# A change to a kernel

A Trainium2 kernel in raw Bass. Each change is traced through the code before it is run; then its result is given, and at the end why.

## The inputs

The reference program's inputs, by name, type and shape:

~~~text
L0_attn_x: float32 [4, 512, 256]
L0_attn_W_K: float32 [16, 128, 256]
L0_attn_W_Q: float32 [16, 128, 256]
L0_attn_W_V: float32 [16, 128, 256]
L0_attn_W_O: float32 [256, 2048]
L0_ffn_down_w: float32 [256, 128]
L0_ffn_down_b: float32 [128]
L0_ffn_up_w: float32 [128, 256]
L0_ffn_up_b: float32 [256]
L0_ffn_router_w: float32 [256, 8]
L0_ffn_router_b: float32 [8]
L0_ffn_shared_w1: float32 [128, 128]
L0_ffn_shared_b1: float32 [128]
L0_ffn_shared_w2: float32 [128, 128]
L0_ffn_shared_b2: float32 [128]
L0_ffn_core_w: float32 [256, 256]
L0_ffn_core_b: float32 [256]
L0_ffn_e0_w1: float32 [128, 128]
L0_ffn_e0_b1: float32 [128]
L0_ffn_e0_w2: float32 [128, 128]
L0_ffn_e0_b2: float32 [128]
L0_ffn_e1_w1: float32 [128, 256]
L0_ffn_e1_b1: float32 [256]
L0_ffn_e1_w2: float32 [256, 128]
L0_ffn_e1_b2: float32 [128]
L0_ffn_e2_w1: float32 [128, 384]
L0_ffn_e2_b1: float32 [384]
L0_ffn_e2_w2: float32 [384, 128]
L0_ffn_e2_b2: float32 [128]
L0_ffn_e3_w1: float32 [128, 512]
L0_ffn_e3_b1: float32 [512]
L0_ffn_e3_w2: float32 [512, 128]
L0_ffn_e3_b2: float32 [128]
L0_ffn_e4_w1: float32 [128, 128]
L0_ffn_e4_b1: float32 [128]
L0_ffn_e4_w2: float32 [128, 128]
L0_ffn_e4_b2: float32 [128]
L0_ffn_e5_w1: float32 [128, 256]
L0_ffn_e5_b1: float32 [256]
L0_ffn_e5_w2: float32 [256, 128]
L0_ffn_e5_b2: float32 [128]
L0_ffn_e6_w1: float32 [128, 384]
L0_ffn_e6_b1: float32 [384]
L0_ffn_e6_w2: float32 [384, 128]
L0_ffn_e6_b2: float32 [128]
L0_ffn_e7_w1: float32 [128, 512]
L0_ffn_e7_b1: float32 [512]
L0_ffn_e7_w2: float32 [512, 128]
L0_ffn_e7_b2: float32 [128]
L0_c: float32 [4, 256]
L0_wmod: float32 [256, 1536]
~~~

## The kernel

This version passes the check below. Parts that the changes do not touch are left out, as marked.

~~~python
from contextlib import ExitStack
import concourse.bass as bass
from concourse import mybir
F32 = mybir.dt.float32
F32R = mybir.dt.float32r
U32 = mybir.dt.uint32
ALU = mybir.AluOpType
ACT = mybir.ActivationFunctionType
AX = mybir.AxisListType
B, S, D, H, DH = 4, 512, 256, 16, 128
NU = B * H
NG = 4
HID = [128, 256, 384, 512, 128, 256, 384, 512]
NC = sum(HID) // 128
EXPERT = [e for e, h in enumerate(HID) for _ in range(h // 128)]
LAG = 3
EULER = 2.718281828459045
WARM = 56
INV = 1.0 / float(DH) ** 0.5
BIG = 3.0e38
F_W1, F_DOWN, F_CORE, F_SH1, F_SH2, F_UP, F_RT = 0, 2560, 2816, 3328, 3456, 3584, 3840
F_END = 3856
W2_END = NC * 128
C_ID, C_MASK, C_EXM, C_IOTA, C_COST, C_RB, C_ONE, C_END = 0, 128, 640, 800, 808, 816, 824, 832
B_DOWN, B_SH1, B_B1, B_SH2, B_END = 0, 1, 2, 22, 23
P_OFF = [0, 128, 384, 768]
S_AT = [(1, 0), (2, 256), (1, 128), (0, 0)]
S_ORDER = [(1, [0, 2]), (0, [3]), (2, [1])]
T_OFF = [0, 512, 1024, 896]
T_AT = [0, 0, 0, 384]
T_COLS = {0: (0, 512), 1: (512, 1024), 2: (1024, 1280)}
T_ORDER = [(2, [2]), (1, [1, 3]), (0, [0])]
def unit(u):
    return u // 16, (u % 16) // 4, u % 4
def attention_plan():
    pre, post = {}, {}
    def put(where, i, *events):
        where.setdefault(i, []).extend(events)
    put(post, 0, ("mg",), ("ms",), ("d0",))
    for b in (1, 2, 3):
        put(post, 3 * b - 3, ("lnp", b))
        put(pre, 3 * b - 2, ("lnn", b))
        put(post, 3 * b - 2, ("h", b, 0))
        put(post, 3 * b - 2 + (b > 1), ("h", b, 1))
    for n in range(4, 16):
        put(pre, 16 * (n // 4 - 1) + 5 + 2 * (n % 4), ("wh", n))
    for n in range(16, 20):
        put(pre, 34 + n, ("wh", n))
    for b in range(3):
        put(post, 53 + 4 * b, ("x2", b))
        put(pre, 54 + 4 * b, ("x2n", b))
        put(post, 54 + 4 * b, ("h2", b, 0))
        put(post, 55 + 4 * b, ("h2", b, 1))
    for b in range(2):
        put(post, 56 + 4 * b, ("r", b))
        put(post, 57 + 4 * b, ("ra", b))
        put(post, 58 + 4 * b, ("rb", b))
        put(post, 59 + 4 * b, ("wt", b))
    put(pre, 62, ("wh", 20), ("wh", 21))
    plan = [("mod0",), ("lnp", 0), ("wh", 0), ("mod",), ("lnn", 0), ("wh", 1), ("wh", 2), ("b1",),
            ("h", 0, 0), ("h", 0, 1), ("q", 0), ("k", 0), ("S", 0), ("q", 1), ("k", 1), ("norm", 0), ("wh", 3),
            ("v", 0, 0), ("v", 0, 1), ("T", 0)]
    for i in range(NU):
        if i + 1 < NU:
            plan.append(("S", i + 1))
        if i + 2 < NU:
            plan += [("q", i + 2), ("k", i + 2)]
        if i + 1 < NU:
            plan.append(("norm", i + 1))
        if i >= 2:
            plan.append(("wo", i // 2 - 1, i % 2))
        plan += pre.get(i, [])
        plan.append(("z", i))
        if i + 2 < NU:
            plan.append(("v", i // 2 + 1, i % 2))
        plan += post.get(i, [])
        if i + 1 < NU:
            plan.append(("T", i + 1))
        if i + 2 == NU:
            plan.append(("dn", 0))
    return plan
def ffn_plan():
    last = NU // 2 - 1
    at = {(0, 1): [("wh", 22), ("wo", last, 0), ("wo", last, 1), ("wl", 0), ("wl", 1), ("wl", 2), ("wl", 3)],
          (0, 3): [("x2", 3)], (0, 5): [("x2n", 3)], (0, 6): [("h2", 3, 0)], (0, 7): [("h2", 3, 1)],
          (0, 9): [("hs", 0, 0)], (0, 11): [("gx", 0, 0), ("hs", 0, 1)], (0, 12): [("r", 2)], (0, 13): [("gx", 0, 1)],
          (0, 15): [("dn", 1)], (0, 17): [("ra", 2)], (0, 18): [("dta", 0)], (0, 19): [("dta", 1)],
          (0, 20): [("dta", 2), ("dt",)], (1, 1): [("rb", 2)], (1, 12): [("wt", 2), ("r", 3)],
          (1, 17): [("ra", 3)], (1, 20): [("rb", 3)], (2, 12): [("wt", 3)]}
    for t in range(1, B):
        at[t, 7] = [("D", t - 1), ("o", t - 1)]
        at[t, 9] = [("up", t - 1, 0)]
        at[t, 11] = [("up", t - 1, 1)]
        for j, ev in ((13, ("hs", t, 0)), (15, ("gx", t, 0)), (15, ("hs", t, 1)), (17, ("gx", t, 1))):
            at.setdefault((t, j), []).append(ev)
        if t + 1 < B:
            at.setdefault((t, 19), []).append(("dn", t + 1))
    chunks = B * (NC + 1)
    plan = []
    for n in range(chunks + LAG):
        if n < chunks:
            plan.append(("w1", n))
        if n >= LAG:
            plan.append(("w2", n - LAG))
        plan += at.get(divmod(n, NC + 1), [])
        if n >= LAG and EXP_OF(n - LAG) != EXP_OF(n - LAG + 1):
            t, e = EXP_OF(n - LAG)
            plan.append(("acc", t, e))
            if e and 8 * t + e + 3 < 8 * B:
                plan.append(("wl", 8 * t + e + 3))
    plan += [("D", B - 1), ("o", B - 1), ("up", B - 1, 0), ("up", B - 1, 1)]
    return plan
def EXP_OF(n):
    t, j = divmod(n, NC + 1)
    return t, (0 if j == 0 else 1 + EXPERT[j - 1])
MISC = {"h": True, "q": True, "k": True, "v": True, "z": True, "wo": False, "h2": True, "r": False,
        "dn": True, "up": False, "wt": False, "D": False, "mg": False, "ms": False, "dt": False}
def build(nc, x, ct, wmod, wat, wfa, wfb, cst, bcol, b2, ub, cb, out, scr, scw):
    plan = attention_plan() + ffn_plan()
    use, rd = {}, {}
    for ev in plan:
        if ev[0] in MISC:
# ... lines 123 to 133 left out
    for ev in plan:
        if ev[0] in ("h", "h2"):
            wo_before[ev] = sum(1 for w in plan[:plan.index(ev)] if w[0] == "wo")
    with ExitStack() as ctx:
        def sb(name, cols, dt=F32, parts=128):
            return ctx.enter_context(nc.sbuf_tensor(name, [parts, cols], dt))
        def sem(name):
            return ctx.enter_context(nc.semaphore(name))
        hh, hl = sb("hh", 4096, F32R), sb("hl", 4096, F32R)
        W = [sb("W0", 8192, F32R), sb("W1", 8192, F32R)]
        X = sb("X", 4096)
        tmp = sb("tmp", 1024)
        fb = sb("fb", 1024)
        stage = sb("stage", 2048)
        cc = sb("cc", C_END)
        gab = sb("gab", 2048)
        bc = sb("bc", B_END)
        rows = sb("rows", 128 + 1024, parts=8)
        oub = sb("oub", 256)
        modt = sb("modt", 32)
        sil = sb("sil", 32)
        mv = sb("mv", 8 + 24)
        rs = sb("rs", 16)
        sm = sb("sm", 4)
# ... lines 158 to 160 left out
        rt = sb("rt", 256)
# ... lines 162 to 164 left out
        Dz = sb("Dz", 128, mybir.dt.bfloat16)
        Dm = sb("Dm", 128, parts=8)
        g0z = sb("g0z", 320, F32R)
        with ExitStack() as att:
            def sa(name, cols, dt=F32):
                return att.enter_context(nc.sbuf_tensor(name, [128, cols], dt))
# ... lines 171 to 174 left out
            PB = sa("PB", 1280)
        Gr = sb("Gr", 4096, F32R)
        ur = sb("ur", 2048, F32R)
        gxh, gxl = sb("gxh", 2048, F32R), sb("gxl", 2048, F32R)
        oh, ol = sb("oh", 512, F32R), sb("ol", 512, F32R)
        prod = sb("prod", 1024)
        G32 = sb("G32", 1024)
        u0 = sb("u0", 512)
        PS = [ctx.enter_context(nc.psum_tensor(f"S{n}", [128, 512], F32)) for n in range(3)]
        PT = [ctx.enter_context(nc.psum_tensor(f"T{n}", [128, 512], F32)) for n in range(2)] + [PS[2]]
        M = [ctx.enter_context(nc.psum_tensor(f"M{n}", [128, 512], F32)) for n in range(3)]
# ... lines 186 to 188 left out
        s_ct, s_wm, s_wm2, s_c, s_b, s_bc, s_g = (sem(n) for n in ("s_ct", "s_wm", "s_wm2", "s_c", "s_b", "s_bc", "s_g"))
# ... lines 190 to 192 left out
        mf, mh, me = sem("mf"), sem("mh"), sem("me")
        s_S, s_M, s_E, s_N, s_T = (sem(n) for n in ("s_S", "s_M", "s_E", "s_N", "s_T"))
        s_ph, s_pl = sem("s_ph"), sem("s_pl")
        s_v, s_a, s_mh = sem("s_v"), sem("s_a"), sem("s_mh")
        s_ve, s_r0, s_xn = sem("s_ve"), sem("s_r0"), sem("s_xn")
        s_lg, s_le, s_wg = sem("s_lg"), sem("s_le"), sem("s_wg")
        s_f1, s_gh, s_gl, s_o, s_ac = (sem(n) for n in ("s_f1", "s_gh", "s_gl", "s_o", "s_ac"))
        s_y, s_hs, s_xg, s_xl = (sem(n) for n in ("s_y", "s_hs", "s_xg", "s_xl"))
        s_g0, s_gz, s_dt, s_dc = (sem(n) for n in ("s_g0", "s_gz", "s_dt", "s_dc"))
        s_z = sem("s_z")
        s_pa, s_oc = sem("s_pa"), sem("s_oc")
        s_ws = [sem(f"s_ws{t}") for t in range(B)]
        s_wb = [sem(f"s_wb{n}") for n in range(4)]
        s_fin, s_out = sem("s_fin"), sem("s_out")
        def bank(ev):
            return M[use[ev] % 3]
        def hT(b, k):
            s = slice(b * 1024 + k * 512, b * 1024 + k * 512 + 512)
            return hh[:, s], hl[:, s]
        def hTc(b, k, c):
            s = slice(b * 1024 + k * 512 + c * 128, b * 1024 + k * 512 + c * 128 + 128)
            return hh[:, s], hl[:, s]
        def wt(slot, at, n):
            return W[slot][:, at:at + n], W[slot][:, 4096 + at:4096 + at + n]
        def zs(h):
            return zt[:, h * 1024:h * 1024 + 512], zt[:, h * 1024 + 512:h * 1024 + 1024]
        def u_at(t):
            o = (t % 2) * 1024
            return ur[:, o:o + 512], ur[:, o + 512:o + 1024]
        def gx_at(t, k):
            o = (t % 2) * 1024 + k * 512
            return gxh[:, o:o + 512], gxl[:, o:o + 512]
        def u32(t):
            return stage[:, 512:1024] if t else u0[:]
        def acc_at(t):
            return stage[:, 1024 + (t % 2) * 512:1536 + (t % 2) * 512]
        def Gs(n):
            o = (n % 4) * 1024
            return Gr[:, o:o + 512], Gr[:, o + 512:o + 1024]
        def wb_at(i):
            o = (i % 2) * 512
            return (gab if i % 4 < 2 else tmp)[:, o:o + 512]
        def wT(t):
            return rows[0:8, 128 + (t % 2) * 512:640 + (t % 2) * 512]
        def xn_at(ev):
            return stage[:, 0:1024] if ev[:2] in (("h2", 3), ("x2n", 3)) else tmp[:]
        def lane(pair, a, n):
            return pair[0][:, a:a + n], pair[1][:, a:a + n]
        def piece(n):
            if n < 16:
                return wat[n // 4][:, (n % 4) * 1024:(n % 4) * 1024 + 1024], (n // 4) % 2, (n % 4) * 1024, 1024
            if n < 20:
                a = (n - 16) * 1024
                w = min(1024, F_END - a)
                return wfa[:, a:a + w], 0, a, w
            a = (n - 20) * 1024
            w = min(1024, W2_END - a)
            return wfb[:, a:a + w], 1, a, w
        def piece_after(n):
            if n < 8:
                return None
            if n < 20:
                return ("wo", 8 * (n // 4) - 9, 1)
            return ("v", NU // 2 - 1, 1)
        block = ctx.enter_context(nc.Block())
        @block.sync
        def _(sp):
            def load(n):
                src, _, _, w = piece(n)
                sp.dma_start(stage[:, (n % 2) * 1024:(n % 2) * 1024 + w], src).then_inc(s_st[n % 2], 16)
            def load_x(b):
                sp.dma_start(X[:, b * 1024:b * 1024 + 1024], x[:, b * 1024:b * 1024 + 1024]).then_inc(s_x[b], 16)
            load_x(0)
            load(0)
            sp.dma_start(cc[:], cst).then_inc(s_c, 16)
            load(1)
            sp.dma_start(X[:, 2048:4096], wmod[:, 1024:3072]).then_inc(s_wm2, 16)
            load_x(1)
            for ev in plan:
                if ev[0] == "ms":
                    sp.wait_ge(mf, use[ev] + 1)
                    load_x(2)
                    load_x(3)
                elif ev[0] == "wh":
                    n = ev[1]
                    if n + 2 < 23:
                        sp.wait_ge(s_wl, n) if n else sp.wait_ge(s_wd, 1)
                        load(n + 2)
                elif ev[0] == "wt":
                    t = ev[1]
                    sp.wait_ge(me, use[ev] + 1)
                    sp.dma_start(scw[8 * t:8 * t + 8, :], wT(t)).then_inc(s_ws[t], 16)
                elif ev[0] == "wl":
                    i = ev[1]
                    sp.wait_ge(s_ws[i // 8], 16)
                    if i < 2:
                        sp.wait_ge(me, use[("wo", NU // 2 - 1, 1)] + 1)
                    elif i < 4:
                        sp.wait_ge(mf, use[("h2", 2, 1)] + 1)
                    else:
                        sp.wait_ge(s_ac, acc_no[divmod(i - 4, 8)[0], (i - 4) % 8 + 1] + 1)
                    sp.dma_start(wb_at(i), scw[i:i + 1, :].broadcast_to([128, 512])).then_inc(s_wb[i % 4], 16)
                elif ev[0] == "up" and ev[2] == 1:
                    t = ev[1]
                    sp.wait_ge(s_fin, 2 * t + 2)
                    sp.dma_start(out[:, t * 1024:t * 1024 + 1024],
                                 X[:, t * 1024:t * 1024 + 1024]).then_inc(s_out, 16)
            sp.wait_ge(s_out, 16 * B)
        @block.gpsimd
        def _(pool):
            pool.memset(rs[:, 12:16], -0.5).then_inc(s_mh, 1)
            pool.memset(ebase[:], float(EULER)).then_inc(s_mh, 1)
            pool.dma_start(bc[:], bcol).then_inc(s_bc, 16)
            pool.dma_start(rows[:, 0:128], b2).then_inc(s_b, 16)
            pool.dma_start(oub[:], ub.broadcast_to([128, 256])).then_inc(s_b, 16)
            pool.dma_start(gab[:, 0:256], cb.broadcast_to([128, 256])).then_inc(s_b, 16)
            ln_no = 0
            pool_chain = 0
            for ev in plan:
                if ev[0] in ("lnp", "x2"):
                    if ln_no == 0:
# ... lines 314 to 317 left out
                if ev[0] == "mg":
# ... lines 319 to 321 left out
                    pool.wait_ge(s_gd, 32)
                    flat = scr.rearrange("(o a) b n -> o (a b n)", o=1)
                    pool.dma_start(gab[:], flat.broadcast_to([128, 2048])).then_inc(s_g, 16)
                if ev[0] == "acc" and ev[2] > 0:
                    _, t, e = ev
                    i = 8 * t + e - 1
                    pool.wait_ge(s_ac, acc_no[(t, e)] + 1)
                    pool.wait_ge(s_pa, i) if i else None
                    pool.tensor_tensor(acc_at(t), acc_at(t), prod[:, (i % 2) * 512:(i % 2) * 512 + 512],
                                       ALU.add).then_inc(s_pa, 1)
                if ev[0] in ("r", "ra"):
                    pool.wait_ge(s_lg, 2 * ev[1] + (1 if ev[0] == "r" else 2))
                    dst, src = (rt[:, 64:96], rt[:, 32:64]) if ev[0] == "r" else (rt[:, 168:172], rt[:, 160:164])
                    w = 32 if ev[0] == "r" else 4
                    pool.tensor_tensor(dst, ebase[:, 0:w], src, ALU.pow).then_inc(s_le, 1)
                if ev[0] == "wh" and ev[1] >= 1:
                    n = ev[1]
# ... lines 339 to 343 left out
                if ev[0] == "wo":
# ... lines 345 to 349 left out
                    pool.tensor_tensor(X[:, a:a + 512], X[:, a:a + 512], fb[:, c2 * 512:c2 * 512 + 512],
                                       ALU.add).then_inc(s_y, 1)
                if ev[0] == "hs":
                    _, t, k = ev
                    pool.wait_ge(me, use[("h2", t, 1)] + 1)
                    pool.wait_ge(mf, use[("h2", 3, 1)] + 1)
                    a, l = hT(t, k)
                    pool.wait_ge(s_xg, 2 * t + k)
                    pool.tensor_tensor(stage[:, 0:512], a.bitcast(F32), l.bitcast(F32), ALU.add).then_inc(s_hs, 1)
                if ev[0] == "up":
                    _, t, c = ev
                    f = fb[:, c * 512:c * 512 + 512].rearrange("p (a n) -> p a n", a=2)
                    g = gab[:, 1024 + t * 256:1280 + t * 256].rearrange("p (a n) -> p a n", a=1)
                    y = X[:, t * 1024 + c * 512:t * 1024 + c * 512 + 512].rearrange("p (a n) -> p a n", a=2)
                    pool.wait_ge(me, use[ev] + 1)
                    pool.tensor_tensor(f, f, g.broadcast_to([128, 2, 256]), ALU.mult).then_inc(s_a, 1)
                    pool_chain += 1
                    pool.wait_ge(s_a, pool_chain)
                    pool.tensor_tensor(y, y, f, ALU.add).then_inc(s_fin, 1)
        @block.scalar
        def _(act):
            act.dma_start(sil[:, 0:8], ct).then_inc(s_ct, 16)
            act.dma_start(PB[:, 0:1024], wmod[:, 0:1024]).then_inc(s_wm, 16)
            def exps(u, ns):
                for n in ns:
                    bk, chunks = S_ORDER[n]
                    act.wait_ge(s_M, 3 * u + n + 1)
                    if u > 0 and n == 0:
                        act.wait_ge(s_N, u)
                    for i in chunks:
                        w = 128 * (i + 1)
                        a = S_AT[i][1]
                        ins = act.activation(PB[:, P_OFF[i]:P_OFF[i] + w], PS[bk][:, a:a + w], ACT.Exp,
                                             bias=nb[:, i:i + 1], scale=-1.0, accum_out=sm[:, i:i + 1])
                    ins.then_inc(s_E, 1)
            for ev in plan:
                kind = ev[0]
                if kind == "mod0":
                    act.wait_ge(s_ct, 16)
                    act.activation(sil[:, 8:16], sil[:, 0:8], ACT.Exp, scale=-1.0).then_inc(s_sil, 1)
                elif kind == "b1":
                    act.wait_ge(s_bc, 16)
                    act.activation(g0[:, 0:20], bc[:, B_B1:B_B1 + 20], ACT.Gelu).then_inc(s_g0, 1)
                    act.activation(sil[:, 24:32], sil[:, 0:8], ACT.Exp)
                elif kind == "wh":
                    n = ev[1]
                    _, slot, a, w = piece(n)
                    act.wait_ge(s_st[n % 2], 16 * (n // 2 + 1))
                    if piece_after(n):
                        act.wait_ge(mf, use[piece_after(n)] + 1)
                    act.copy(wt(slot, a, w)[0], stage[:, (n % 2) * 1024:(n % 2) * 1024 + w]).then_inc(s_wh, 1)
                elif kind in ("h", "h2"):
                    _, b, k = ev
# ... lines 403 to 464 left out
        def _(pe):
            def mm3(o, lhs, rhs, start, stop, **kw):
                pe.matmul(o, lhs[0], rhs[0], start=start, stop=False, **kw)
                pe.matmul(o, lhs[0], rhs[1], start=False, stop=False, **kw)
                return pe.matmul(o, lhs[1], rhs[0], start=False, stop=stop, **kw)
            pe.wait_ge(s_z, 1)
            for _ in range(WARM):
                pe.matmul(M[0][:, 0:128], Dz[:], Dz[:], start=True, stop=True)
            ln_no = 0
            for ev in plan:
                kind = ev[0]
                if kind in MISC:
                    m = use[ev]
                    o = bank(ev)
                    if m >= 3:
                        pe.wait_ge(me, m - 2)
                if kind == "mod":
                    pe.wait_ge(s_wm, 16)
                    pe.wait_ge(s_sil, 2)
                    wm = PB[:, 0:1024].rearrange("p (k n) -> p k n", k=2)
# ... lines 485 to 487 left out
                            ins = pe.matmul(PS[0][:, 4 * n:4 * n + 4], wm[:, k, 128 * n:128 * n + 128], sl[:, k, :],
                                            start=(k == 0), stop=(k == 1))
                    ins.then_inc(s_mod, 1)
                elif kind == "mg":
                    pe.wait_ge(s_wm2, 16)
                    wm = X[:, 2048:4096].rearrange("p (k n) -> p k n", k=2)
                    for k in range(2):
# ... lines 495 to 502 left out
                elif kind in ("h", "h2"):
                    _, b, k = ev
                    if k == 0:
                        pe.wait_ge(s_xn, ln_no + 1)
                        ln_no += 1
                    if m == 0:
                        pe.wait_ge(s_c, 16)
                    for c in range(4):
                        ins = pe.transpose(o[:, 128 * c:128 * c + 128],
                                           xn_at(ev)[:, 256 * c + 128 * k:256 * c + 128 * k + 128], ident)
# ... lines 513 to 612 left out
                elif kind == "w2":
                    n = ev[1]
                    t, j = divmod(n, NC + 1)
                    X_ = acc_no[EXP_OF(n)]
# ... lines 617 to 653 left out
                elif kind == "D":
                    t = ev[1]
                    pe.wait_ge(me, use[("wt", t)] + 1)
                    if t == 0:
                        pe.wait_ge(me, use[("dt",)] + 1)
                    pe.matmul(o[:], Dm[0:8, :], wT(t), start=True, stop=True).then_inc(mf, 1)
                elif kind == "up":
                    _, t, c2 = ev
                    pe.wait_ge(s_oc, t + 1)
                    pe.wait_ge(s_xl, 2 * t + 2)
                    for c in range(2):
# ... lines 665 to 673 left out
        def _(v):
            chain = [0]
            s_l = ctx.enter_context(nc.semaphore("s_l"))
            def link(ins):
                chain[0] += 1
                ins.then_inc(s_l, 1)
                v.wait_ge(s_l, chain[0])
            def bcast(ap, shape):
                return ap.broadcast_to(shape)
            def per(ap):
                return bcast(ap.rearrange("p (a n) -> p a n", n=1), [128, 4, 8])
            def stats(src, parts=4):
                for c in range(parts):
                    ins = v.bn_stats(mv[:, 8 + 6 * c:14 + 6 * c], src[:, 256 * c:256 * c + 256])
                link(ins)
                for c in range(parts):
                    ins = v.bn_aggr(mv[:, 2 * c:2 * c + 2], mv[:, 8 + 6 * c:14 + 6 * c])
                link(ins)
                v.tensor_scalar(rs[:, 0:4], mv[:, 1:8:2], 1e-5, None, ALU.add).then_inc(s_ve, 1)
            def normal(n, src, dst, parts=4):
                v.wait_ge(s_r0, n + 1)
                for c in range(parts):
                    ins = v.tensor_scalar(dst[:, 256 * c:256 * c + 256], src[:, 256 * c:256 * c + 256],
                                          mv[:, 2 * c:2 * c + 1], rs[:, 4 + c:5 + c], ALU.subtract, ALU.mult)
                ins.then_inc(s_xn, 1)
            def silu():
                v.wait_ge(s_ct, 16)
                v.wait_ge(s_sil, 1)
                link(v.tensor_scalar(sil[:, 16:24], sil[:, 8:16], 1.0, None, ALU.add))
                link(v.reciprocal(sil[:, 16:24], sil[:, 16:24]))
                v.tensor_tensor(sil[:, 16:24], sil[:, 16:24], sil[:, 0:8], ALU.mult).then_inc(s_sil, 1)
# ... lines 705 to 709 left out
            for ev in plan:
# ... lines 711 to 774 left out
                elif kind in ("q", "k", "v", "z"):
# ... lines 776 to 784 left out
                    else:
                        hi, lo = zs(ev[1] % 4)
                    v.tensor_tensor(lo, bank(ev)[:], hi.bitcast(F32), ALU.subtract).then_inc(me, 1)
                elif kind == "S":
                    u = ev[1]
                    if u > 0:
                        v.wait_ge(s_E, 3 * u)
                    for n, (bk, chunks) in enumerate(S_ORDER):
                        v.wait_ge(s_S, 3 * u + n + 1)
                        for i in chunks:
                            a, w = S_AT[i][1], 128 * (i + 1)
# ... lines 796 to 829 left out
                elif kind == "r":
                    b = ev[1]
                    v.wait_ge(mf, use[ev] + 1)
                    L = rt[:, 0:32]
# ... lines 834 to 836 left out
                    v.tensor_tensor(L3, bank(ev)[:, 0:32].rearrange("p (a n) -> p a n", a=4),
                                    bcast(rb, [128, 4, 8]), ALU.add).then_inc(me, 1)
                    v.wait_ge(me, use[ev] + 1)
                    link(v.tensor_tensor(L3, L3, bcast(co, [128, 4, 8]), ALU.subtract))
# ... lines 841 to 843 left out
                    v.tensor_tensor(e0.rearrange("p (a n) -> p a n", a=4), L3, per(mx), ALU.subtract)\
                     .then_inc(s_lg, 1)
                elif kind == "ra":
                    v.wait_ge(s_le, 2 * r_no + 1)
                    mx = rt[:, 96:100]
                    pr = rt[:, 64:96]
                    pr3 = pr.rearrange("p (a n) -> p a n", a=4)
# ... lines 851 to 862 left out
                    v.tensor_tensor(rt[:, 160:164], rt[:, 129:160:8], rt[:, 128:160:8], ALU.subtract)\
                     .then_inc(s_lg, 1)
                elif kind == "rb":
                    b = ev[1]
                    v.wait_ge(s_le, 2 * r_no + 2)
                    idx = rt[:, 0:32]
                    io = cc[:, C_IOTA:C_IOTA + 8].rearrange("p (a n) -> p a n", a=1)
                    ee, ga_, gb_ = rt[:, 168:172], rt[:, 172:176], rt[:, 176:180]
# ... lines 871 to 902 left out
                elif kind == "wt":
# ... lines 904 to 906 left out
                    elif ev[1] >= 2:
                        v.wait_ge(s_ws[ev[1] - 2], 16)
                        v.wait_ge(mf, use[("D", ev[1] - 2)] + 1)
                    v.tensor_copy(wT(ev[1]), bank(ev)[0:8, :]).then_inc(me, 1)
                elif kind == "D":
                    t = ev[1]
                    v.wait_ge(s_pa, 8 * t + 8)
                    v.wait_ge(mf, use[ev] + 1)
                    v.tensor_tensor(acc_at(t), acc_at(t), bank(ev)[:], ALU.add).then_inc(me, 1)
                elif kind == "acc":
                    _, t, e = ev
                    n = acc_no[(t, e)]
                    v.wait_ge(s_o, n + 1)
                    if e == 0:
                        if t == 0:
                            v.wait_ge(s_wl, 21)
                        if t >= 2:
                            v.wait_ge(s_oc, t - 1)
                        v.tensor_scalar(acc_at(t), PT[n % 2][:], 0.1, bc[:, B_SH2:B_SH2 + 1], ALU.mult,
                                        ALU.add).then_inc(s_ac, 1)
                    else:
                        i = 8 * t + e - 1
                        v.wait_ge(s_wb[i % 4], 16 * (i // 4 + 1))
                        if i >= 2:
                            v.wait_ge(s_pa, i - 1)
                        v.tensor_tensor(prod[:, (i % 2) * 512:(i % 2) * 512 + 512], PT[n % 2][:], wb_at(i),
                                        ALU.mult).then_inc(s_ac, 1)
                elif kind == "o":
                    t = ev[1]
                    v.wait_ge(me, use[("D", t)] + 1)
                    if t:
                        v.wait_ge(mf, use[("up", t - 1, 1)] + 1)
                    link(v.tensor_copy(oh[:], acc_at(t)))
                    v.tensor_tensor(ol[:], acc_at(t), oh[:].bitcast(F32), ALU.subtract).then_inc(s_oc, 1)
                elif kind == "dn":
                    v.wait_ge(mh, rd[ev] + 1)
# ... lines 943 to 961 left out
                elif kind == "up":
                    _, t, c2 = ev
                    v.wait_ge(mf, use[ev] + 1)
                    if t:
                        v.wait_ge(s_fin, 2 * t - 1 + c2)
                    f = fb[:, 512 * c2:512 * c2 + 512].rearrange("p (a n) -> p a n", a=2)
                    ob = oub[:].rearrange("p (a n) -> p a n", a=1)
                    v.tensor_tensor(f, bank(ev)[:].rearrange("p (a n) -> p a n", a=2), bcast(ob, [128, 2, 256]),
                                    ALU.add).then_inc(me, 1)
def kernel(**inputs):
    import numpy as np
    import concourse.bacc as bacc
    from concourse.bass_utils import run_bass_kernel_spmd
    A = {k: np.asarray(v) for k, v in inputs.items()}
    f = "L0_ffn_"
    def rowsplit(w):
        k = w.shape[0] // 128
        return w.reshape(k, 128, -1).transpose(1, 0, 2).reshape(128, -1)
    def perhead(w):
        return w.reshape(4, 4, 128, 2, 128).transpose(0, 4, 3, 1, 2).reshape(4, 128, 1024)
    wo = A["L0_attn_W_O"].reshape(256, 4, 4, 128).transpose(1, 3, 2, 0).reshape(4, 128, 1024)
    wat = np.concatenate([perhead(A["L0_attn_W_Q"]), perhead(A["L0_attn_W_K"]), perhead(A["L0_attn_W_V"]), wo], 2)
    wfa = np.concatenate([A[f"{f}e{e}_w1"] for e in range(8)] +
                         [rowsplit(A[f + "down_w"]), rowsplit(A[f + "core_w"]), A[f + "shared_w1"],
                          A[f + "shared_w2"], A[f + "up_w"], rowsplit(A[f + "router_w"])], 1)
    wfb = np.concatenate([rowsplit(A[f"{f}e{e}_w2"]) for e in range(8)], 1)
    b1 = np.concatenate([A[f"{f}e{e}_b1"].reshape(-1, 128).T for e in range(8)], 1)
    bcol = np.concatenate([A[f + "down_b"][:, None], A[f + "shared_b1"][:, None], b1,
                           A[f + "shared_b2"][:, None]], 1)
    b2 = np.stack([A[f"{f}e{e}_b2"] for e in range(8)])
    cst = np.zeros((128, C_END), np.float32)
    cst[:, C_ID:C_ID + 128] = np.eye(128)
    cst[:, C_MASK + 384:C_MASK + 512] = np.where(np.tril(np.ones((128, 128))) > 0, 0, -1e10)
    for c, e in enumerate(EXPERT):
        cst[:, C_EXM + 8 * c:C_EXM + 8 * c + 8] = np.arange(8) != e
    cst[:, C_IOTA:C_IOTA + 8] = np.arange(8)
    cst[:, C_COST:C_COST + 8] = np.float32(1e-7) * (np.array(HID, np.float32) * 256)
    cst[:, C_ONE:C_ONE + 8] = 1
    cst[:, C_RB:C_RB + 8] = A[f + "router_b"][None]
    wm = A["L0_wmod"]
    wm = np.concatenate([wm[:, 0:768], wm[:, 1280:1536], wm[:, 768:1280]], 1)
    ins = {
        "x": rowsplit(A["L0_attn_x"].reshape(2048, 256)),
        "ct": rowsplit(np.ascontiguousarray(A["L0_c"].T)),
        "wmod": np.concatenate([rowsplit(wm[:, 0:512]), rowsplit(wm[:, 512:])], 1),
        "wat": wat, "wfa": wfa, "wfb": wfb, "cst": cst, "bcol": bcol, "b2": b2,
        "ub": A[f + "up_b"][None], "cb": A[f + "core_b"][None],
    }
    nc = bacc.Bacc("TRN2", target_bir_lowering=False, num_devices=1)
    arrays, aps = {}, {}
    for name, a in ins.items():
        arrays["in_" + name] = np.ascontiguousarray(a)
        aps[name] = nc.dram_tensor("in_" + name, a.shape, F32, kind="ExternalInput").ap()
    out = nc.dram_tensor("out_0", (128, 4096), F32, kind="ExternalOutput").ap()
    scr = nc.dram_tensor("scr", (2, 4, 256), F32, kind="Internal").ap()
    scw = nc.dram_tensor("scw", (8 * B, 512), F32, kind="Internal").ap()
    build(nc, **aps, out=out, scr=scr, scw=scw)
    r = run_bass_kernel_spmd(nc, [arrays], core_ids=[0])
    y = np.asarray(r.results[0]["out_0"])
    return y.reshape(128, 16, 256).transpose(1, 0, 2).reshape(4, 512, 256)
~~~

## The check

Each version is built for the chip and then run in the instruction-level simulator with its race detector on. The run must end, and the outputs must be finite and agree with the reference within bounds. A version can fail by a data race, a semaphore race, a deadlock, NaN or inf, wrong values, a read of memory that it has not written, or a refusal by the build. The simulator fills memory that was never written with NaN and refuses most reads of bytes that still belong to an earlier tile. The race detector takes semaphore waits and drains, with what follows from them, as order. Queue order serves between TensorE's matmuls and transposes, except in the row-tile case below; on another engine it does not order a compute instruction's write after an earlier compute instruction's read, whatever the distance. It also counts as data races, when nothing orders them, two engines on one PSUM bank and 32-partition quadrant, reads included; two matmuls from different row tiles of one tiling mode into one bank and quadrant; and two Pool instructions in which different Q7 cores both read or both write the same 16 partitions, the cores being counted from each operand's start partition. A wait on an engine's compute instruction covers its earlier compute instructions. Most reads of SBUF or PSUM bytes last written under another tensor's name are refused, padding included.

## Change 1, to the kernel above

~~~diff
--- before.py
+++ after.py
@@ -15,7 +15,7 @@
 EXPERT = [e for e, h in enumerate(HID) for _ in range(h // 128)]
 LAG = 3
 EULER = 2.718281828459045
-WARM = 56
+WARM = 56, 4, 24
 INV = 1.0 / float(DH) ** 0.5
 BIG = 3.0e38
 F_W1, F_DOWN, F_CORE, F_SH1, F_SH2, F_UP, F_RT = 0, 2560, 2816, 3328, 3456, 3584, 3840
@@ -52,13 +52,13 @@
         put(post, 54 + 4 * b, ("h2", b, 0))
         put(post, 55 + 4 * b, ("h2", b, 1))
     for b in range(2):
-        put(post, 56 + 4 * b, ("r", b))
+        put(post, 56 + 4 * b, ("r", b), *[("rp", b, c) for c in range(4)])
         put(post, 57 + 4 * b, ("ra", b))
         put(post, 58 + 4 * b, ("rb", b))
         put(post, 59 + 4 * b, ("wt", b))
     put(pre, 62, ("wh", 20), ("wh", 21))
-    plan = [("mod0",), ("lnp", 0), ("wh", 0), ("mod",), ("lnn", 0), ("wh", 1), ("wh", 2), ("b1",),
-            ("h", 0, 0), ("h", 0, 1), ("q", 0), ("k", 0), ("S", 0), ("q", 1), ("k", 1), ("norm", 0), ("wh", 3),
+    plan = [("b1",), ("mod0",), ("lnp", 0), ("wh", 0), ("wh", 1), ("lnn", 0), ("mod",),
+            ("h", 0, 0), ("h", 0, 1), ("wh", 2), ("q", 0), ("k", 0), ("S", 0), ("q", 1), ("k", 1), ("norm", 0), ("wh", 3),
             ("v", 0, 0), ("v", 0, 1), ("T", 0)]
     for i in range(NU):
         if i + 1 < NU:
@@ -73,9 +73,9 @@
         plan.append(("z", i))
         if i + 2 < NU:
             plan.append(("v", i // 2 + 1, i % 2))
-        plan += post.get(i, [])
         if i + 1 < NU:
             plan.append(("T", i + 1))
+        plan += post.get(i, [])
         if i + 2 == NU:
             plan.append(("dn", 0))
     return plan
@@ -83,18 +83,28 @@
     last = NU // 2 - 1
     at = {(0, 1): [("wh", 22), ("wo", last, 0), ("wo", last, 1), ("wl", 0), ("wl", 1), ("wl", 2), ("wl", 3)],
           (0, 3): [("x2", 3)], (0, 5): [("x2n", 3)], (0, 6): [("h2", 3, 0)], (0, 7): [("h2", 3, 1)],
-          (0, 9): [("hs", 0, 0)], (0, 11): [("gx", 0, 0), ("hs", 0, 1)], (0, 12): [("r", 2)], (0, 13): [("gx", 0, 1)],
-          (0, 15): [("dn", 1)], (0, 17): [("ra", 2)], (0, 18): [("dta", 0)], (0, 19): [("dta", 1)],
-          (0, 20): [("dta", 2), ("dt",)], (1, 1): [("rb", 2)], (1, 12): [("wt", 2), ("r", 3)],
-          (1, 17): [("ra", 3)], (1, 20): [("rb", 3)], (2, 12): [("wt", 3)]}
+          (0, 9): [("hs", 0, 0)], (0, 11): [("gx", 0, 0), ("hs", 0, 1)], (0, 13): [("gx", 0, 1)],
+          (0, 14): [("r", 2)], (0, 15): [("dn", 1)], (0, 18): [("dta", 0)], (0, 19): [("dta", 1)],
+          (0, 20): [("dta", 2), ("dt",)], (1, 6): [("D", 0)], (1, 12): [("wt", 2)], (1, 14): [("r", 3)],
+          (2, 12): [("wt", 3)]}
+    def put(t, j, *events):
+        at.setdefault((t, j), []).extend(events)
+    for t in range(2):
+        for c in range(4):
+            put(t, 16 + c, ("rp", t + 2, c))
+        put(t + 1, 1, ("ra", t + 2))
+        put(t + 1, 3, ("rb", t + 2))
     for t in range(1, B):
-        at[t, 7] = [("D", t - 1), ("o", t - 1)]
-        at[t, 9] = [("up", t - 1, 0)]
-        at[t, 11] = [("up", t - 1, 1)]
-        for j, ev in ((13, ("hs", t, 0)), (15, ("gx", t, 0)), (15, ("hs", t, 1)), (17, ("gx", t, 1))):
-            at.setdefault((t, j), []).append(ev)
+        put(t, 2, ("D", t), ("xb", t - 1))
+        put(t, 6, ("o", t - 1))
+        put(t, 8, ("up", t - 1, 0))
+        put(t, 10, ("up", t - 1, 1))
+        put(t, 11, ("hs", t, 0))
+        put(t, 13, ("gx", t, 0), ("hs", t, 1))
+        put(t, 15, ("gx", t, 1))
         if t + 1 < B:
-            at.setdefault((t, 19), []).append(("dn", t + 1))
+            put(t, 17, ("dn", t + 1))
+    put(B - 1, 18, ("xb", B - 1))
     chunks = B * (NC + 1)
     plan = []
     for n in range(chunks + LAG):
@@ -108,13 +118,14 @@
             plan.append(("acc", t, e))
             if e and 8 * t + e + 3 < 8 * B:
                 plan.append(("wl", 8 * t + e + 3))
-    plan += [("D", B - 1), ("o", B - 1), ("up", B - 1, 0), ("up", B - 1, 1)]
+    plan += [("o", B - 1), ("up", B - 1, 0), ("up", B - 1, 1)]
     return plan
 def EXP_OF(n):
     t, j = divmod(n, NC + 1)
     return t, (0 if j == 0 else 1 + EXPERT[j - 1])
 MISC = {"h": True, "q": True, "k": True, "v": True, "z": True, "wo": False, "h2": True, "r": False,
         "dn": True, "up": False, "wt": False, "D": False, "mg": False, "ms": False, "dt": False}
+OWN = [("acc", B - 1, 8)]
 def build(nc, x, ct, wmod, wat, wfa, wfb, cst, bcol, b2, ub, cb, out, scr, scw):
     plan = attention_plan() + ffn_plan()
     use, rd = {}, {}
@@ -151,7 +162,7 @@
         rows = sb("rows", 128 + 1024, parts=8)
         oub = sb("oub", 256)
         modt = sb("modt", 32)
-        sil = sb("sil", 32)
+        sil = sb("sil", 24)
         mv = sb("mv", 8 + 24)
         rs = sb("rs", 16)
         sm = sb("sm", 4)
@@ -178,6 +189,7 @@
         gxh, gxl = sb("gxh", 2048, F32R), sb("gxl", 2048, F32R)
         oh, ol = sb("oh", 512, F32R), sb("ol", 512, F32R)
         prod = sb("prod", 1024)
+        gob = sb("gob", 256)
         G32 = sb("G32", 1024)
         u0 = sb("u0", 512)
         PS = [ctx.enter_context(nc.psum_tensor(f"S{n}", [128, 512], F32)) for n in range(3)]
@@ -200,6 +212,8 @@
         s_y, s_hs, s_xg, s_xl = (sem(n) for n in ("s_y", "s_hs", "s_xg", "s_xl"))
         s_g0, s_gz, s_dt, s_dc = (sem(n) for n in ("s_g0", "s_gz", "s_dt", "s_dc"))
         s_z = sem("s_z")
+        s_xb = sem("s_xb")
+        s_id = sem("s_id")
         s_pa, s_oc = sem("s_pa"), sem("s_oc")
         s_ws = [sem(f"s_ws{t}") for t in range(B)]
         s_wb = [sem(f"s_wb{n}") for n in range(4)]
@@ -264,8 +278,9 @@
                 sp.dma_start(X[:, b * 1024:b * 1024 + 1024], x[:, b * 1024:b * 1024 + 1024]).then_inc(s_x[b], 16)
             load_x(0)
             load(0)
-            sp.dma_start(cc[:], cst).then_inc(s_c, 16)
+            sp.dma_start(cc[:, 0:128], cst[:, 0:128]).then_inc(s_id, 16)
             load(1)
+            sp.dma_start(cc[:, 128:], cst[:, 128:]).then_inc(s_c, 16)
             sp.dma_start(X[:, 2048:4096], wmod[:, 1024:3072]).then_inc(s_wm2, 16)
             load_x(1)
             for ev in plan:
@@ -292,12 +307,12 @@
                     else:
                         sp.wait_ge(s_ac, acc_no[divmod(i - 4, 8)[0], (i - 4) % 8 + 1] + 1)
                     sp.dma_start(wb_at(i), scw[i:i + 1, :].broadcast_to([128, 512])).then_inc(s_wb[i % 4], 16)
-                elif ev[0] == "up" and ev[2] == 1:
-                    t = ev[1]
-                    sp.wait_ge(s_fin, 2 * t + 2)
-                    sp.dma_start(out[:, t * 1024:t * 1024 + 1024],
-                                 X[:, t * 1024:t * 1024 + 1024]).then_inc(s_out, 16)
-            sp.wait_ge(s_out, 16 * B)
+                elif ev[0] == "up" and (ev[2] == 1 or ev[1] == B - 1):
+                    _, t, c = ev
+                    sp.wait_ge(s_fin, 2 * t + c + 1)
+                    s = slice(t * 1024 + 512 * c * (t == B - 1), t * 1024 + 512 * (c + 1))
+                    sp.dma_start(out[:, s], X[:, s]).then_inc(s_out, 16)
+            sp.wait_ge(s_out, 16 * (B + 1))
         @block.gpsimd
         def _(pool):
             pool.memset(rs[:, 12:16], -0.5).then_inc(s_mh, 1)
@@ -307,7 +322,6 @@
             pool.dma_start(oub[:], ub.broadcast_to([128, 256])).then_inc(s_b, 16)
             pool.dma_start(gab[:, 0:256], cb.broadcast_to([128, 256])).then_inc(s_b, 16)
             ln_no = 0
-            pool_chain = 0
             for ev in plan:
                 if ev[0] in ("lnp", "x2"):
                     if ln_no == 0:
@@ -322,17 +336,19 @@
                     pool.wait_ge(s_gd, 32)
                     flat = scr.rearrange("(o a) b n -> o (a b n)", o=1)
                     pool.dma_start(gab[:], flat.broadcast_to([128, 2048])).then_inc(s_g, 16)
-                if ev[0] == "acc" and ev[2] > 0:
+                if ev[0] == "acc" and ev[2] > 0 and ev not in OWN:
                     _, t, e = ev
                     i = 8 * t + e - 1
                     pool.wait_ge(s_ac, acc_no[(t, e)] + 1)
                     pool.wait_ge(s_pa, i) if i else None
                     pool.tensor_tensor(acc_at(t), acc_at(t), prod[:, (i % 2) * 512:(i % 2) * 512 + 512],
                                        ALU.add).then_inc(s_pa, 1)
-                if ev[0] in ("r", "ra"):
-                    pool.wait_ge(s_lg, 2 * ev[1] + (1 if ev[0] == "r" else 2))
-                    dst, src = (rt[:, 64:96], rt[:, 32:64]) if ev[0] == "r" else (rt[:, 168:172], rt[:, 160:164])
-                    w = 32 if ev[0] == "r" else 4
+                if ev[0] in ("rp", "ra"):
+                    pool.wait_ge(s_lg, 2 * ev[1] + (1 if ev[0] == "rp" else 2))
+                    if ev[0] == "rp":
+                        w, dst, src = 8, rt[:, 64 + 8 * ev[2]:72 + 8 * ev[2]], rt[:, 32 + 8 * ev[2]:40 + 8 * ev[2]]
+                    else:
+                        w, dst, src = 4, rt[:, 168:172], rt[:, 160:164]
                     pool.tensor_tensor(dst, ebase[:, 0:w], src, ALU.pow).then_inc(s_le, 1)
                 if ev[0] == "wh" and ev[1] >= 1:
                     n = ev[1]
@@ -356,16 +372,24 @@
                     a, l = hT(t, k)
                     pool.wait_ge(s_xg, 2 * t + k)
                     pool.tensor_tensor(stage[:, 0:512], a.bitcast(F32), l.bitcast(F32), ALU.add).then_inc(s_hs, 1)
-                if ev[0] == "up":
+                if ev[0] == "xb":
+                    t = ev[1]
+                    g = gab[:, 1024 + t * 256:1280 + t * 256]
+                    if t:
+                        pool.wait_ge(s_xb, 2 * t)
+                    pool.wait_ge(s_xn, B + t + 1)
+                    pool.wait_ge(s_g, 16)
+                    pool.tensor_tensor(gob[:], oub[:], g, ALU.mult).then_inc(s_xb, 1)
+                    pool.wait_ge(s_xb, 2 * t + 1)
+                    y = X[:, t * 1024:t * 1024 + 1024].rearrange("p (a n) -> p a n", a=4)
+                    gg = gob[:].rearrange("p (a n) -> p a n", a=1)
+                    pool.tensor_tensor(y, y, gg.broadcast_to([128, 4, 256]), ALU.add).then_inc(s_xb, 1)
+                if ev[0] == "up" and ev[1] < B - 1:
                     _, t, c = ev
-                    f = fb[:, c * 512:c * 512 + 512].rearrange("p (a n) -> p a n", a=2)
-                    g = gab[:, 1024 + t * 256:1280 + t * 256].rearrange("p (a n) -> p a n", a=1)
-                    y = X[:, t * 1024 + c * 512:t * 1024 + c * 512 + 512].rearrange("p (a n) -> p a n", a=2)
+                    y = X[:, t * 1024 + c * 512:t * 1024 + c * 512 + 512]
+                    pool.wait_ge(s_xb, 2 * t + 2)
                     pool.wait_ge(me, use[ev] + 1)
-                    pool.tensor_tensor(f, f, g.broadcast_to([128, 2, 256]), ALU.mult).then_inc(s_a, 1)
-                    pool_chain += 1
-                    pool.wait_ge(s_a, pool_chain)
-                    pool.tensor_tensor(y, y, f, ALU.add).then_inc(s_fin, 1)
+                    pool.tensor_tensor(y, y, fb[:, c * 512:c * 512 + 512], ALU.add).then_inc(s_fin, 1)
         @block.scalar
         def _(act):
             act.dma_start(sil[:, 0:8], ct).then_inc(s_ct, 16)
@@ -390,7 +414,6 @@
                 elif kind == "b1":
                     act.wait_ge(s_bc, 16)
                     act.activation(g0[:, 0:20], bc[:, B_B1:B_B1 + 20], ACT.Gelu).then_inc(s_g0, 1)
-                    act.activation(sil[:, 24:32], sil[:, 0:8], ACT.Exp)
                 elif kind == "wh":
                     n = ev[1]
                     _, slot, a, w = piece(n)
@@ -468,8 +491,10 @@
                 pe.matmul(o, lhs[0], rhs[1], start=False, stop=False, **kw)
                 return pe.matmul(o, lhs[1], rhs[0], start=False, stop=stop, **kw)
             pe.wait_ge(s_z, 1)
-            for _ in range(WARM):
-                pe.matmul(M[0][:, 0:128], Dz[:], Dz[:], start=True, stop=True)
+            def warm(n):
+                for _ in range(n):
+                    pe.matmul(PT[0][:, 0:128], Dz[:], Dz[:], start=True, stop=True)
+            warm(WARM[0])
             ln_no = 0
             for ev in plan:
                 kind = ev[0]
@@ -478,7 +503,9 @@
                     o = bank(ev)
                     if m >= 3:
                         pe.wait_ge(me, m - 2)
-                if kind == "mod":
+                if kind == "wh" and ev[1] == 2:
+                    warm(WARM[2])
+                elif kind == "mod":
                     pe.wait_ge(s_wm, 16)
                     pe.wait_ge(s_sil, 2)
                     wm = PB[:, 0:1024].rearrange("p (k n) -> p k n", k=2)
@@ -488,6 +515,7 @@
                             ins = pe.matmul(PS[0][:, 4 * n:4 * n + 4], wm[:, k, 128 * n:128 * n + 128], sl[:, k, :],
                                             start=(k == 0), stop=(k == 1))
                     ins.then_inc(s_mod, 1)
+                    warm(WARM[1])
                 elif kind == "mg":
                     pe.wait_ge(s_wm2, 16)
                     wm = X[:, 2048:4096].rearrange("p (k n) -> p k n", k=2)
@@ -506,7 +534,7 @@
                         pe.wait_ge(s_xn, ln_no + 1)
                         ln_no += 1
                     if m == 0:
-                        pe.wait_ge(s_c, 16)
+                        pe.wait_ge(s_id, 16)
                     for c in range(4):
                         ins = pe.transpose(o[:, 128 * c:128 * c + 128],
                                            xn_at(ev)[:, 256 * c + 128 * k:256 * c + 128 * k + 128], ident)
@@ -654,8 +682,7 @@
                 elif kind == "D":
                     t = ev[1]
                     pe.wait_ge(me, use[("wt", t)] + 1)
-                    if t == 0:
-                        pe.wait_ge(me, use[("dt",)] + 1)
+                    pe.wait_ge(me, use[("dt",)] + 1)
                     pe.matmul(o[:], Dm[0:8, :], wT(t), start=True, stop=True).then_inc(mf, 1)
                 elif kind == "up":
                     _, t, c2 = ev
@@ -789,6 +816,8 @@
                     u = ev[1]
                     if u > 0:
                         v.wait_ge(s_E, 3 * u)
+                    else:
+                        v.wait_ge(s_c, 16)
                     for n, (bk, chunks) in enumerate(S_ORDER):
                         v.wait_ge(s_S, 3 * u + n + 1)
                         for i in chunks:
@@ -844,7 +873,7 @@
                     v.tensor_tensor(e0.rearrange("p (a n) -> p a n", a=4), L3, per(mx), ALU.subtract)\
                      .then_inc(s_lg, 1)
                 elif kind == "ra":
-                    v.wait_ge(s_le, 2 * r_no + 1)
+                    v.wait_ge(s_le, 5 * r_no + 4)
                     mx = rt[:, 96:100]
                     pr = rt[:, 64:96]
                     pr3 = pr.rearrange("p (a n) -> p a n", a=4)
@@ -864,7 +893,7 @@
                      .then_inc(s_lg, 1)
                 elif kind == "rb":
                     b = ev[1]
-                    v.wait_ge(s_le, 2 * r_no + 2)
+                    v.wait_ge(s_le, 5 * r_no + 5)
                     idx = rt[:, 0:32]
                     io = cc[:, C_IOTA:C_IOTA + 8].rearrange("p (a n) -> p a n", a=1)
                     ee, ga_, gb_ = rt[:, 168:172], rt[:, 172:176], rt[:, 176:180]
@@ -910,9 +939,15 @@
                     v.tensor_copy(wT(ev[1]), bank(ev)[0:8, :]).then_inc(me, 1)
                 elif kind == "D":
                     t = ev[1]
-                    v.wait_ge(s_pa, 8 * t + 8)
-                    v.wait_ge(mf, use[ev] + 1)
-                    v.tensor_tensor(acc_at(t), acc_at(t), bank(ev)[:], ALU.add).then_inc(me, 1)
+                    if t == 0:
+                        v.wait_ge(s_pa, 8)
+                        v.wait_ge(mf, use[ev] + 1)
+                        v.tensor_tensor(acc_at(t), acc_at(t), bank(ev)[:], ALU.add).then_inc(me, 1)
+                    else:
+                        v.wait_ge(mf, use[ev] + 1)
+                        if t >= 2:
+                            v.wait_ge(s_oc, t - 1)
+                        v.tensor_scalar(acc_at(t), bank(ev)[:], bc[:, B_SH2:B_SH2 + 1], None, ALU.add).then_inc(me, 1)
                 elif kind == "acc":
                     _, t, e = ev
                     n = acc_no[(t, e)]
@@ -920,10 +955,12 @@
                     if e == 0:
                         if t == 0:
                             v.wait_ge(s_wl, 21)
-                        if t >= 2:
-                            v.wait_ge(s_oc, t - 1)
-                        v.tensor_scalar(acc_at(t), PT[n % 2][:], 0.1, bc[:, B_SH2:B_SH2 + 1], ALU.mult,
-                                        ALU.add).then_inc(s_ac, 1)
+                            v.tensor_scalar(acc_at(t), PT[n % 2][:], 0.1, bc[:, B_SH2:B_SH2 + 1], ALU.mult,
+                                            ALU.add).then_inc(s_ac, 1)
+                        else:
+                            v.wait_ge(me, use[("D", t)] + 1)
+                            v.scalar_tensor_tensor(out=acc_at(t), in0=PT[n % 2][:], scalar=0.1, in1=acc_at(t),
+                                                   op0=ALU.mult, op1=ALU.add).then_inc(s_ac, 1)
                     else:
                         i = 8 * t + e - 1
                         v.wait_ge(s_wb[i % 4], 16 * (i // 4 + 1))
@@ -931,10 +968,18 @@
                             v.wait_ge(s_pa, i - 1)
                         v.tensor_tensor(prod[:, (i % 2) * 512:(i % 2) * 512 + 512], PT[n % 2][:], wb_at(i),
                                         ALU.mult).then_inc(s_ac, 1)
+                        if ev in OWN:
+                            v.wait_ge(s_ac, n + 1)
+                            v.wait_ge(s_pa, i)
+                            link(v.tensor_tensor(acc_at(t), acc_at(t), prod[:, (i % 2) * 512:(i % 2) * 512 + 512],
+                                                 ALU.add))
                 elif kind == "o":
                     t = ev[1]
-                    v.wait_ge(me, use[("D", t)] + 1)
-                    if t:
+                    if t == 0:
+                        v.wait_ge(me, use[("D", t)] + 1)
+                    else:
+                        if t < B - 1:
+                            v.wait_ge(s_pa, 8 * t + 8)
                         v.wait_ge(mf, use[("up", t - 1, 1)] + 1)
                     link(v.tensor_copy(oh[:], acc_at(t)))
                     v.tensor_tensor(ol[:], acc_at(t), oh[:].bitcast(F32), ALU.subtract).then_inc(s_oc, 1)
@@ -964,10 +1009,16 @@
                     v.wait_ge(mf, use[ev] + 1)
                     if t:
                         v.wait_ge(s_fin, 2 * t - 1 + c2)
-                    f = fb[:, 512 * c2:512 * c2 + 512].rearrange("p (a n) -> p a n", a=2)
-                    ob = oub[:].rearrange("p (a n) -> p a n", a=1)
-                    v.tensor_tensor(f, bank(ev)[:].rearrange("p (a n) -> p a n", a=2), bcast(ob, [128, 2, 256]),
-                                    ALU.add).then_inc(me, 1)
+                    fbuf = fb[:, 512 * c2:512 * c2 + 512]
+                    f = fbuf.rearrange("p (a n) -> p a n", a=2)
+                    g = gab[:, 1024 + t * 256:1280 + t * 256].rearrange("p (a n) -> p a n", a=1)
+                    v.tensor_tensor(f, bank(ev)[:].rearrange("p (a n) -> p a n", a=2), bcast(g, [128, 2, 256]),
+                                    ALU.mult).then_inc(me, 1)
+                    if t == B - 1:
+                        v.wait_ge(me, use[ev] + 1)
+                        v.wait_ge(s_xb, 2 * t + 2)
+                        y = X[:, t * 1024 + c2 * 512:t * 1024 + c2 * 512 + 512]
+                        v.tensor_tensor(y, y, fbuf, ALU.add).then_inc(s_fin, 1)
 def kernel(**inputs):
     import numpy as np
     import concourse.bacc as bacc
~~~

### Trace

1. Hunks in order.
- `WARM` becomes a triple.
- `rp` events are added, four per batch. The opening plan is reordered. `T(i+1)` moves ahead of `post`.
- The FFN `at` table gets new places for D, xb, o, up, hs, gx, dn, r, ra and rb. The tail of the plan loses `D`. `OWN` names acc (3,8).
- `sil` shrinks to 24, `gob` (256 columns) is new, and so are `s_xb` and `s_id`. The `cc` load is split.
- The output store of the last batch is split in two.
- Pool: the pow is split, `xb` is added, and `up` shrinks to one add with `pool_chain` gone.
- Scalar loses an Exp into sil[24:32].
- PE warm-ups now write PT[0]. The h wait uses `s_id`, and every D waits for dt.
- Vector: `s_c` wait at S 0, `s_le` thresholds 5r+4 and 5r+5, D, acc, o and up rewritten.

2. Space. `gob` adds 1024 bytes. The printed persistent tensors come to 37,963 words. The later group Gr 4096, ur 2048, gx 4096, oh/ol 1024, prod 1024, gob 256, G32 1024, u0 512 gives 14,080. Together that is 52,043 words less 8 for sil, so 208,140 bytes. The Trainium skill's SBUF page gives about 208 KiB usable. That leaves about 4,700 bytes for ebase, nb, g0 and whatever else six omitted lines hold. Those known names are small; the omitted widths cannot be closed.

3. Overlay. `gob` shifts G32 and u0 up by 256 words over the released attention tensors, of which `PB` is last. u0 may be written at `("dn", 0)` while unit 63 is unfinished. In the new plan at i=62, T 63 still precedes `dn 0`, so PE's mf for dn follows the T 63 work. A shift upward can only move further into PB or past it. gob is first written at xb 0, after Pool's hs waits on h2 (3,1), issued by PE after z 63. Ordered.

4. Warm-ups. `pe.matmul(PT[0][:, 0:128], Dz...)` runs at the start, after mod (4) and at wh 2 (24). PT[0] has its own bank, nothing reads it before T 0, and T 0 is later in the same TensorE queue. `Dz` is ready by `s_z`. No mf count is touched.

5. Split constants. h 0 transposes read ident only, covered by `s_id` ≥ 16. The mask is read by Vector at S 0 behind `v.wait_ge(s_c, 16)`. PE at T 0 and Scalar's exps wait on Vector work after that. Columns 128: and 0:128 are disjoint. Could an omitted reader before S 0 have relied on PE's old s_c wait? Lines 711 to 774 are left out, so this is not shown.

6. Opening order. Scalar runs b1, mod0, wh 0, wh 1, h, wh 2. SP: wh 1 waits `s_wl` 1, then load(3); wh 2 waits 2. Vector does lnn 0 before mod, and lnn needs only Pool's `s_r0`, queued at lnp 0. PE's mod needs `s_sil` 2, from mod0 on Scalar and lnp 0 on Vector. No cycle appears. The removed Exp wrote columns with no printed reader.

7. `post` after T. h (1,0) and (1,1) are at i=1, q 4 at i=2; h (3,1) at i=8, q 12 at i=10. lnn 2 at pre 4 follows h (1,1). r 0, ra 0, rb 0 and wt 0 keep i=56 to 59. The order holds on all engines alike.

8. Pow split. Each batch gives s_le four from rp and one from ra. Batch 0 thresholds are 4 and 5; batch 3: 19 and 20. s_lg for rp 3 is 7, the increment of r 3. Does rp 3 overwrite rt[64:96] still being read? r 3 at (1,14) follows rb 2 at (1,3) on Vector, and s_lg 7 covers both. r_no's increment is omitted, though the old pair 2r+1, 2r+2 has the same form.

9. D. D 1 is at n=23, D 0 at n=27, D 2 at (2,2), D 3 at (3,2). wt 2 is (1,12), wt 3 is (2,12), each before its D; wt 2 waits on D 0, wt 3 on D 1, both earlier. dt is (0,20), before all. wl 16 comes after acc (1,5) at (1,14), later than wt 2. D 1 writes stage[1536:2048] after Vector's `s_wl` 21 wait at acc (0,0). D 2 writes acc_at(0) after `s_oc` 1, so o 0 has read it.

10. acc. acc (1,0) is n=24, after D 1, and waits on me. `scalar_tensor_tensor` has one PSUM input and one SBUF input, legal. The sum is 0.1·shared + bias + D, as before. D 0 waits s_pa 8; o 1 waits 16, o 2 waits 24. acc (3,8) has i=31: Pool gives exactly 31 s_pa increments, Vector waits 31 and its own s_ac, adds, and `link` guards o 3.

11. xb. `pool.wait_ge(s_xn, B + t + 1)` is x2n t, so Vector's X reads are over. gob is written at s_xb 2t+1 and the X add gives 2t+2; the next gob write waits 2t. oub: no s_b wait is printed here. But the `gab` DMA before s_g overwrites gab[0:256], which cb's DMA wrote under the shared s_b; a wait for the full 48 on that shared count would order that pair, and s_g ≥ 16 would then likely cover oub as well. Lines 319 to 321, where that wait would sit, are omitted.

12. Vector `up` now reads gab[1024:]. up 0 at (1,8) follows D 0's wait on s_pa 8. Pool acc (0,8) is issued at n=23 after xb 0, which waited s_g. Covered. wb_at uses only gab[0:1024].

13. s_fin has two incrementing engines: Pool gives 6, Vector 2. Suspicion: up (3,1) waits 6, and Vector's up (3,0) increment after waiting only 5 could supply the sixth. Before that increment Vector runs `v.wait_ge(s_xb, 2 * t + 2)`, value 8, which is xb 3 at (3,18). Pool's up (2,1) is at (3,10), earlier. The Pool's six are therefore in before Vector adds the seventh. SP waits 2, 4, 6, 7, 8 and each is unambiguous.

14. fb and X. up (3,c) writes fb after s_fin 5 or 6, waits me before reading it, then adds into X after xb 3. Five stores match `16 * (B + 1)`. bank·g plus oub·g equals the old product, (bank + oub)·g. Whether omitted lines 345 to 349 use the removed `pool_chain` is not shown.

15. gx 2 at (2,13) follows up (0,1), its buffer's last reader, at (1,10) in the plan; the order between the engines rests on waits that the change does not touch.

16. No fault is established. The riskiest access is Vector's new increment of s_fin beside Pool's, closed by the s_xb 8 wait. What remains is omitted code: the SBUF total, s_b and early cc readers. The forecast is a pass.

Verdict before the run: it passes the check (chance of passing: 82 in 100).

### Result

The version passed the check.

## Why change 1 passed

A near version failed with a data race:

~~~text
RaceCondition: Single-core race (core 0)
READ(Dm) without proper synchronization with prior op WRITE(Dm) which is DVE instruction #1590, but this READ is only synchronized with DVE instructions through #1589.
Prior Instruction I-12211 : DVE TensorCopy wait:S[mf]>=346 out=[dt.float32@Dm_set:[[128, 8], [1, 128]]] in=[dt.float32@M0_set+128:[[512, 8], [1, 128]]]  update:S[me]++1
Current Instruction I-8917 :  PE Matmult wait:S[me]>=339 out=[dt.float32@M1_set:[[512, 128], [1, 512]]] in=[dt.float32@rows_set+640:[[1152, 8], [1, 512]], dt.float32@Dm_set:[[128, 8], [1, 128]]] start_tensor_calc=True stop_tensor_calc=True tile_size=(32, 128) tile_position=(0, 0)  update:S[mf]++1
~~~

From that version to this one:

~~~diff
--- before.py
+++ after.py
@@ -683,6 +683,5 @@
                     t = ev[1]
                     pe.wait_ge(me, use[("wt", t)] + 1)
-                    if t == 0:
-                        pe.wait_ge(me, use[("dt",)] + 1)
+                    pe.wait_ge(me, use[("dt",)] + 1)
                     pe.matmul(o[:], Dm[0:8, :], wT(t), start=True, stop=True).then_inc(mf, 1)
                 elif kind == "up":
@@ -818,4 +817,6 @@
                     if u > 0:
                         v.wait_ge(s_E, 3 * u)
+                    else:
+                        v.wait_ge(s_c, 16)
                     for n, (bk, chunks) in enumerate(S_ORDER):
                         v.wait_ge(s_S, 3 * u + n + 1)
~~~

The riskiest spot is the first read of `Dm`. The new plan puts `("D", t)` at (t, 2) for t ≥ 1 and `("D", 0)` at (1, 6). PE therefore meets D 1 at n = 23 and D 0 at n = 27. Any wait placed only on D 0 comes too late.

The near version kept `if t == 0:` before the dt wait. Its message shows a PE Matmult reading `rows_set+640`, which is wT(1), and `Dm_set`, with wait `me>=339`. The prior write is DVE TensorCopy #1590 into `Dm_set`, while the read is ordered only through #1589. So D 1 waited for wt 1 but not for the dt copy.

The passing version makes `pe.wait_ge(me, use[("dt",)] + 1)` unconditional, so D 1 is ordered too. In the original kernel D 0 came first in the PE queue, and its wait also protected every later D.

The rule comes from the check and the message: a cross-engine read needs a semaphore wait that reaches the write. A place in the plan gives none.

The second differing line, `v.wait_ge(s_c, 16)` at S 0, replaces order that PE's old `s_c` wait gave before `s_id` took its place. The near version ran S 0 without it, and its message does not name that pair.

On a chip. No chip run of this version is shown, and a pass in the simulator leaves that open.

The trace in hindsight. Step 9 comes nearest to the cause. It places D 1 at n = 23 and D 0 at n = 27, but closes with "dt is (0,20), before all". That is plan order; the cross-engine order comes from the unconditional me wait, which only step 1 mentions.

Step 5 closes the `cc` split with the right line, and step 13 closes the shared `s_fin` soundly. The pass settles, for the checker, the doubts left on omitted lines: the space total in step 2, early `cc` readers in step 5, `r_no` in step 8, the `s_b` wait in step 11, which was a guess, and `pool_chain` in step 14.

To carry over. When a plan is reordered so that another event becomes the first reader of a shared buffer, check that any wait guarded by an index such as `t == 0` still runs on that engine before the new first read.
